# A change to a kernel

A Trainium2 kernel in raw Bass. Each change is traced through the code before it is run; then its result is given, and at the end why.

## The inputs

The reference program's inputs, by name, type and shape:

~~~text
L0_attn_a_x: float32 [4, 512, 256]
L0_attn_a_Wq: float32 [256, 1280]
L0_attn_a_Wdkv: float32 [256, 64]
L0_attn_a_Wkr: float32 [256, 64]
L0_attn_a_Wukv: float32 [64, 512]
L0_attn_a_Wo: float32 [256, 256]
L0_attn_b_residual: float32 [2, 256, 256]
L0_attn_b_W_in: float32 [256, 1344]
L0_attn_b_conv_w: float32 [768, 4]
L0_attn_b_conv_b: float32 [768]
L0_attn_b_A_log: float32 [64]
L0_attn_b_D: float32 [64]
L0_attn_b_dt_bias: float32 [64]
L0_attn_b_norm_w: float32 [512]
L0_attn_b_W_out: float32 [512, 256]
L0_attn_b_mup_vector: float32 [1344]
L0_ffn_W1: float32 [8, 256, 512]
L0_ffn_b1: float32 [8, 512]
L0_ffn_W2: float32 [8, 512, 512]
L0_ffn_b2: float32 [8, 512]
L0_ffn_W3: float32 [8, 512, 256]
L0_ffn_b3: float32 [8, 256]
L0_ffn_Wg: float32 [256, 8]
L0_ffn_bg: float32 [8]
~~~

## The kernel

This version passes the check below. Parts that the changes do not touch are left out, as marked.

~~~python
import itertools
from contextlib import ExitStack
import numpy as np
import concourse.bass as bass
from concourse import mybir
F32 = mybir.dt.float32
F16 = mybir.dt.float16
BF16 = mybir.dt.bfloat16
I32 = mybir.dt.int32
ALU = mybir.AluOpType
ACT = mybir.ActivationFunctionType
AX = mybir.AxisListType
ds = bass.ds
P = 128
B, S, D = 4, 512, 256
# ... lines 16 to 20 left out
HD = DH + DR
HALF = DR // 2
ATT_SCALE = float(HD) ** -0.5
# ... lines 24 to 34 left out
class Tensors:
    def __init__(self, nc, ctx, stage):
        self.nc, self.ctx, self.stage, self.sems = nc, ctx, stage, []
    def sb(self, name, shape, dt=F32):
        return self.ctx.enter_context(self.nc.sbuf_tensor(f"{self.stage}_{name}", shape, dt))
# ... lines 40 to 43 left out
        at = self.nc.sbuf_base + (-self.nc.sbuf_base) % 32
# ... lines 45 to 48 left out
    def sem(self, name):
        self.sems.append(self.ctx.enter_context(self.nc.semaphore(f"{self.stage}_{name}")))
        return self.sems[-1]
# ... lines 52 to 54 left out
    def clear(self):
        numbers = sorted(s.num for s in self.sems)
        with self.nc.Block() as block:
            @block.gpsimd
            def _(pool):
                start = numbers[0]
                for at, n in enumerate(numbers):
# ... lines 62 to 64 left out
def wait_alone(eng, sem, value, passed):
    eng.wait_ge(sem, value)
    eng.sem_inc(passed, 1)
class Chain:
    def __init__(self, eng, sem, passed=None):
        self.eng, self.sem, self.passed, self.base, self.n = eng, sem, passed, 0, 0
    def __call__(self, ins):
        self.n += 1
        ins.then_inc(self.sem, 1)
        if self.passed is None:
            self.eng.wait_ge(self.sem, self.base + self.n)
        else:
            wait_alone(self.eng, self.sem, self.base + self.n, self.passed)
# ... lines 78 to 84 left out
class SplitWeights:
    def __init__(self, t, parts):
        self.parts = parts
        self.staged = [t.sb(f"staged{i}", list(high.shape)) for i, (_, high, _) in enumerate(parts)]
# ... lines 89 to 95 left out
    def scalar(self, act, g):
        for i in self.split_at(g):
            act.wait_ge(self.loaded[i], 16)
            act.activation(whole(self.parts[i][1]), whole(self.staged[i]), ACT.Copy).then_inc(self.high_ready, 1)
# ... lines 100 to 106 left out
def layer_norm_stage(nc, stage, X, XTh, XTl, identf, make_alongside):
    G = NT // TB
    with ExitStack() as ctx:
# ... lines 110 to 114 left out
        bank = t.banks()
# ... lines 116 to 162 left out
        def _(act):
# ... lines 164 to 166 left out
            def normalise(g):
# ... lines 168 to 170 left out
                for i in range(1, TB):
                    n = g * TB + i
                    last = act.activation(ring[:, g % 2, i, :], X[:, n, :], ACT.Identity, scale=rs[:, n:n + 1], bias=shift[:, n:n + 1])
                last.then_inc(norm_act, 1)
            def copy_turned(g):
                for k in range(KD):
                    act.wait_ge(xpose_ready, g * KD + k + 1)
                    act.activation(XTh[:, k, tok(g)], bank[g % 2 * KD + k][:, :], ACT.Copy).then_inc(high_ready, 1)
# ... lines 179 to 194 left out
                if g >= 2:
                    pe.wait_ge(low_ready, KD * (g - 1))
                for k in range(KD):
                    for i in range(TB):
                        ins = pe.transpose(bank[g % 2 * KD + k][:, i * P:(i + 1) * P], ring[:, g % 2, i, k * P:(k + 1) * P],
                                           identf[:, :])
                    ins.then_inc(xpose_ready, 1)
        @block.sync
        def _(sp):
            alongside.sync(sp)
        @block.gpsimd
        def _(pool):
            alongside.gpsimd(pool)
def constants_stage(nc, x, cos, sin, X, identf, identb, upper_neg, cosT, sinT):
    with ExitStack() as ctx:
        t = Tensors(nc, ctx, "const")
        loaded, cleared, made = t.sem("loaded"), t.sem("cleared"), t.sem("made")
        block = t.block()
        @block.sync
        def _(sp):
            sp.dma_start(X[:, :, :], x.rearrange("b (t p) d -> p (b t) d", p=P)).then_inc(loaded, 16)
            sp.dma_start(cosT[:, :], cos).then_inc(loaded, 16)
            sp.dma_start(sinT[:, :], sin).then_inc(loaded, 16)
            sp.wait_ge(loaded, 48)
        @block.gpsimd
        def _(pool):
            pool.memset(identf[:, :], 0.0).then_inc(cleared, 1)
            pool.memset(upper_neg[:, :], 0.0).then_inc(cleared, 1)
            pool.wait_ge(cleared, 2)
            pool.affine_select(out=identf[:, :], in_=identf[:, :], compare_op=ALU.not_equal, fill=1.0, base=0,
                               pattern=[[-1, P]], channel_multiplier=1).then_inc(made, 1)
            pool.affine_select(out=upper_neg[:, :], in_=upper_neg[:, :], compare_op=ALU.is_ge, fill=-1e30, base=0,
                               pattern=[[-1, P]], channel_multiplier=1).then_inc(made, 1)
            pool.wait_ge(made, 2)
            pool.tensor_copy(identb[:, :], identf[:, :]).then_inc(made, 1)
            pool.wait_ge(made, 3)
def attention_stage(nc, X, XTh, XTl, weights, identf, identb, upper_neg, cosT, sinT, ffn_w, split_w, nope, xn_rows):
    (wrh, wrl), (wxh, wxl), (wuh, wul), (woh, wol) = weights
    QN_AT, LAT_AT, KR_AT = 0, NH * DH, NH * DH + LAT
    NG, NPR = B * NH, B * NH // 2
    QK = DR + 3 * DH
    with ExitStack() as ctx:
        t = Tensors(nc, ctx, "att")
        Q, KB = t.sb("Q", [P, NH, 2, S], F16), t.sb("KB", [P, NH, S], F16)
# ... lines 239 to 244 stand in the diff
        vh, vl = v[:, :, :, :, 0, :], v[:, :, :, :, 1, :]
        both = t.sb("both", [P, TB, DH])
        prob = t.sb("prob", [P, 2, 10 * P])
        pth, ptl = t.sb("pth", [P, 2, 10 * P], F16), t.sb("ptl", [P, 2, 10 * P], F16)
        nmax = t.sb("nmax", [P, 2, TB])
        rinv = t.sb("rinv", [P, TB])
        O = t.sb("O", [P, 2, TB, D])
        oTh, oTl = t.sb("oTh", [P, KD, S], F16), t.sb("oTl", [P, KD, S], F16)
        zeros = t.sb("zeros", [1, D])
        piece, halves = t.sb("piece", [P, 2, PIECE]), t.sb("halves", [P, 2, 2, PIECE], F16)
        bank = t.banks()
        sem = t.sem
# ... lines 257 to 262 stand in the diff
        pT_ready, pT_high, pT_low = sem("pT_ready"), sem("pT_high"), sem("pT_low")
        out_ready, inverted, out_copied = sem("out_ready"), sem("inverted"), sem("out_copied")
        passed, zeros_made, rows_cleared, ones_made = sem("passed"), sem("zeros_made"), sem("rows_cleared"), sem("ones_made")
        piece_in, piece_out = [[sem(f"piece_{what}{i}") for i in range(2)] for what in ("in", "out")]
        nope_out, nope_in = {n: sem(f"{n}_out") for n in ("qn", "kn")}, [sem(f"nope_in{i}") for i in range(2)]
        piece_high, piece_low = sem("piece_high"), sem("piece_low")
        block = t.block()
        units = [(2, [(3, 0)]), (3, [(2, 0)]), (4, [(1, 0), (0, 2 * P)])]
        p_at = {3: 0, 2: 4 * P, 1: 7 * P, 0: 9 * P}
        chunks = [(0, 4 * P), (4 * P, 3 * P), (7 * P, 3 * P)]
        START = [("qn", 0), ("lat", 0), ("kn", 0), ("kr", 0), ("pair", 0), ("pair", 1), ("v", 0)]
        def job_at(g):
            b, h = divmod(g, NH)
            if h % 2 == 0:
                pr = g // 2 + 2
                return ("pair", pr) if pr < NPR else None
            name = {1: "oT", 3: "op", 5: "lat", 7: "qn", 9: "kn", 11: "kr", 13: "v"}.get(h)
            n = b - 1 if h < 5 else b + 1
            return (name, n) if name and 0 <= n < B else None
        done = START + [job_at(g) for g in range(NG) if job_at(g)] + [("oT", B - 1), ("op", B - 1)]
        nth = {job: n for n, job in enumerate(done)}
        nth_second = {job: n for n, job in enumerate(j for j in done if j[0] != "lat")}
        ropes = [j for j in done if j[0] in ("pair", "kr")]
        turn = {job: n for n, job in enumerate(ropes)}
        def wait_drained(eng, job):
            eng.wait_ge(first_drained, nth[job] + 1)
            if job in nth_second:
                eng.wait_ge(second_drained, nth_second[job] + 1)
        def moved_by(pr):
            return 16 * 4 * (pr // 2 + 1)
        HALF_IN = 16 * 7
        @block.sync
        def _(sp):
            sp.wait_ge(zeros_made, 1)
            sp.dma_start(xn_rows[0:1, :], zeros[:, :]).then_inc(rows_cleared, 16)
            def load(n):
                e, q = divmod(n, PIECES)
                sp.dma_start(piece[:, n % 2, :], ffn_w[e, q, :, :]).then_inc(piece_in[n % 2], 16)
            def store(n):
                e, q = divmod(n, PIECES)
                sp.wait_ge(piece_low, n + 1)
                sp.dma_start(split_w[e, :, :].rearrange("p (x n) -> p x n", x=2)[:, :, q * PIECE:(q + 1) * PIECE],
                             halves[:, n % 2, :, :]).then_inc(piece_out[n % 2], 16)
            def put_nope(job):
# ... lines 307 to 310 left out
                for x, part in enumerate((qnh, qnl) if what == "qn" else (knh, knl)):
                    sp.dma_start(nope[what == "kn", x, :, :].rearrange("(t p) n -> p t n", p=P), part[:, :, :]).then_inc(nope_out[what], 16)
            def get_nope(job, half):
# ... lines 314 to 318 left out
                for r, x in enumerate((0, 0, 1) if what == "qn" else (0, 1, 0)):
                    rows = slice(DR + r * DH, DR + (r + 1) * DH)
                    to = Q[rows, heads, 1, :] if what == "qn" else KB[rows, heads, :]
                    sp.dma_start(to, nope[what == "kn", x, half * P:(half + 1) * P, :].rearrange("(h d) n -> d h n", d=DH)
                                 ).then_inc(nope_in[half], 16)
            def get_keys(b, half):
                heads = slice(half * NH // 2, (half + 1) * NH // 2)
                sp.wait_ge(rope_low, turn["kr", b] + 1)
                sp.dma_start(KB[0:DR, heads, :], krl[:, :].unsqueeze(1).broadcast_to([DR, NH // 2, S])).then_inc(nope_in[half], 16)
            def assemble(pr):
# ... lines 329 to 331 left out
                sp.wait_ge(rope_high, turn["pair", pr] + 1)
                for x in range(2):
                    rows = slice(x * DR, (x + 1) * DR)
                    sp.dma_start(Q[0:DR, 2 * p + x, :, :], pair[rows, pr % 2, 0, :].unsqueeze(1).broadcast_to([DR, 2, S])
                                 ).then_inc(moved[pr % 2], 16)
                sp.wait_ge(rope_low, turn["pair", pr] + 1)
                for x in range(2):
                    rows = slice(x * DR, (x + 1) * DR)
                    sp.dma_start(Q[DR:2 * DR, 2 * p + x, 0, :], pair[rows, pr % 2, 1, :]).then_inc(moved[pr % 2], 16)
# ... lines 341 to 358 left out
                if b + 1 < B:
                    if h == 9:
                        put_nope(("qn", b + 1))
                    if h == 11:
                        put_nope(("kn", b + 1))
                        get_nope(("qn", b + 1), 0)
                    if h == 13:
                        get_keys(b + 1, 0)
                        get_nope(("kn", b + 1), 0)
                if g % 2:
                    n = g // 2
                    store(n)
                    if n + 2 < NE * PIECES:
                        load(n + 2)
            for i in range(2):
                sp.wait_ge(piece_out[i], 16 * (NE * PIECES // 2))
            sp.wait_ge(rows_cleared, 16)
        @block.tensor
        def _(pe):
            def project(out, wh, wl, at, width, b):
                tok = slice(b * S, (b + 1) * S)
                for k in range(KD):
                    ins = product3(pe, out, (wh[:, k, at:at + width], wl[:, k, at:at + width]), (XTh[:, k, tok], XTl[:, k, tok]),
                                   k == 0, k == KD - 1)
                return ins
            def values(x):
                for i in (2 * x, 2 * x + 1):
                    ins = product3(pe, bank[x][:, (i % 2) * D:(i % 2 + 1) * D],
                                   (ckh[:, i * P:(i + 1) * P], ckl[:, i * P:(i + 1) * P]), (wuh[:, D:], wul[:, D:]), True, True)
                return ins
            def turn_output(b, k):
                for i in range(TB):
                    ins = pe.transpose(bank[k][:, i * P:(i + 1) * P], O[:, b % 2, i, k * P:(k + 1) * P], identf[:, :])
                return ins
            def project_output(x):
                for i in (2 * x, 2 * x + 1):
                    for k in range(KD):
                        tok = slice(i * P, (i + 1) * P)
                        ins = product3(pe, bank[x][:, (i % 2) * D:(i % 2 + 1) * D], (oTh[:, k, tok], oTl[:, k, tok]),
                                       (woh[:, k, :], wol[:, k, :]), k == 0, k == KD - 1)
                return ins
            def keys(x):
                return product3(pe, bank[x][:, :], (wuh[:, x * P:(x + 1) * P], wul[:, x * P:(x + 1) * P]),
                                (ckh[:, :], ckl[:, :]), True, True)
# ... lines 403 to 410 stand in the diff
                if what in ("kn", "v"):
                    wait_drained(pe, ("lat", n))
                if what == "oT":
                    pe.wait_ge(out_copied, (n + 1) * NH)
                if what == "op":
                    wait_drained(pe, ("oT", n))
            def first_half(job):
                if job is None:
                    return
                what, n = job
                wait_inputs(job)
                if nth[job]:
                    pe.wait_ge(first_drained, nth[job])
                if what == "pair":
                    ins = project(bank[0][:, :], wrh, wrl, n % (NH // 2) * P, P, n // (NH // 2))
                elif what == "kr":
                    ins = project(bank[0][:, :], wxh, wxl, KR_AT, P, n)
                elif what == "lat":
                    ins = project(bank[0][0:LAT, :], wxh, wxl, LAT_AT, LAT, n)
                elif what == "qn":
                    ins = project(bank[0][:, :], wxh, wxl, QN_AT, P, n)
                elif what == "kn":
                    ins = keys(0)
                elif what == "v":
                    ins = values(0)
                elif what == "oT":
                    ins = turn_output(n, 0)
                else:
                    ins = project_output(0)
                ins.then_inc(first_ready, 1)
            def second_half(job):
                if job is None or job[0] == "lat":
                    return
                what, n = job
                wait_inputs(job)
                if nth_second[job]:
                    pe.wait_ge(second_drained, nth_second[job])
                if what in ("pair", "kr"):
                    ins = turn_half(job)
                elif what == "qn":
                    ins = project(bank[1][:, :], wxh, wxl, QN_AT + P, P, n)
                elif what == "kn":
                    ins = keys(1)
                elif what == "v":
                    ins = values(1)
                elif what == "oT":
                    ins = turn_output(n, 1)
                else:
                    ins = project_output(1)
                ins.then_inc(second_ready, 1)
            def scores(g, u):
                b, h = divmod(g, NH)
                if u == 0 and g % 2 == 0:
                    pe.wait_ge(moved[g // 2 % 2], moved_by(g // 2))
                    pe.wait_ge(rope_high, turn["kr", b] + 1)
                    pe.wait_ge(nope_in[h // (NH // 2)], HALF_IN * (b + 1))
                if g >= 1:
                    pe.wait_ge(prob_ready, 3 * (g - 1) + u + 1)
                bk, tiles = units[u]
                for i, at in tiles:
# ... lines 471 to 497 left out
                        pe.matmul(bank[7][:, out_at:out_at + 2 * (DH + 1)], pth[:, g % 2, at:at + P],
                                  v[:, b % 2, j, h, :, :].rearrange("p x d -> p (x d)"), start=j == 0, stop=False)
                        ins = pe.matmul(bank[7][:, out_at:out_at + DH + 1], ptl[:, g % 2, at:at + P], v[:, b % 2, j, h, 0, :],
                                        start=False, stop=j == i)
                ins.then_inc(out_ready, 1)
            first_half(START[0])
            for job, following in zip(START, START[1:] + [None]):
                first_half(following)
                second_half(job)
            for u in range(3):
                scores(0, u)
            for g in range(NG):
                job, more = job_at(g), g + 1 < NG
                transpose_probs(g, 0)
                transpose_probs(g, 1)
                if more:
                    scores(g + 1, 0)
                first_half(job)
                if g >= 1:
                    weigh_values(g - 1)
                if more:
                    scores(g + 1, 1)
                transpose_probs(g, 2)
                if more:
                    scores(g + 1, 2)
                second_half(job)
            weigh_values(NG - 1)
            for job in (("oT", B - 1), ("op", B - 1)):
                first_half(job)
                second_half(job)
        @block.scalar
        def _(act):
            def probs(g, u):
                bk, tiles = units[u]
                act.wait_ge(max_ready, 3 * g + u + 1)
                for i, at in tiles:
                    n = (i + 1) * P
                    ins = act.activation(prob[:, g % 2, p_at[i]:p_at[i] + n], bank[bk][:, at:at + n], ACT.Exp,
                                         bias=nmax[:, g % 2, i:i + 1])
                ins.then_inc(prob_ready, 1)
            def high_probs(g, c):
                at, n = chunks[c]
                act.wait_ge(pT_ready, 3 * g + c + 1)
                act.activation(pth[:, g % 2, at:at + n], bank[5 + (3 * g + c) % 2][:, 0:n], ACT.Copy).then_inc(pT_high, 1)
# ... lines 542 to 549 stand in the diff
                if x == 0:
                    act.wait_ge(first_ready, nth[job] + 1)
                else:
                    act.wait_ge(second_ready, nth_second[job] + 1)
                if what in ("qn", "kn") and n:
                    act.wait_ge(nope_out[what], 32 * n)
                if what == "lat":
                    act.activation(ckh[:, :], bank[0][0:LAT, :], ACT.Copy).then_inc(lat_high, 1)
                elif what == "qn":
                    act.activation(qnh[:, x, :], bank[x][:, :], ACT.Copy).then_inc(qn_high, 1)
                elif what == "kn":
                    act.activation(knh[:, x, :], bank[x][:, :], ACT.Copy, scale=ATT_SCALE).then_inc(kn_high, 1)
                elif what == "v":
                    act.activation(vh[:, n % 2, 2 * x:2 * x + 2, :, 0:DH],
# ... lines 564 to 569 stand in the diff
                act.wait_ge(second_ready, nth_second[job] + 1)
                if what == "kr":
                    ins = act.activation(KA[:, n % 2, :], bank[1][:, :], ACT.Copy)
                else:
                    if n >= 2:
                        act.wait_ge(moved[n % 2], moved_by(n - 2))
                    ins = act.activation(pair[:, n % 2, 0, :], bank[1][:, :], ACT.Copy)
                ins.then_inc(rope_high, 1)
                if r >= 2:
                    act.wait_ge(rope_low, r - 1)
                act.activation(rope[:, r % 2, :], bank[1][:, :], ACT.Copy).then_inc(second_drained, 1)
            for job in START:
                high_half(job, 0)
                high_half(job, 1)
            probs(0, 0)
            probs(0, 1)
            for g in range(NG):
                job, last, more = job_at(g), job_at(g - 1) if g else None, g + 1 < NG
                high_probs(g, 0)
                probs(g, 2)
                if last:
                    high_half(last, 1)
                high_probs(g, 1)
                if more:
                    probs(g + 1, 0)
                if job:
                    high_half(job, 0)
                high_probs(g, 2)
                if more:
                    probs(g + 1, 1)
            for x in range(2):
                high_half(("oT", B - 1), x)
        @block.vector
        def _(dve):
            halves_of = lambda a: a[:, :].rearrange("p (b x r) -> p b x r", x=2, r=HALF)
            for x in range(2):
                dve.tensor_scalar(halves_of(swap)[:, :, x, :], halves_of(identf)[:, :, 1 - x, :], -1.0, None, ALU.mult).then_inc(swap_made, 1)
            dve.memset(zeros[:, :], 0.0).then_inc(zeros_made, 1)
            dve.memset(vh[:, :, :, :, DH:DH + 1], 1.0).then_inc(ones_made, 1)
            dve.memset(vl[:, :, :, :, DH:DH + 1], 0.0).then_inc(ones_made, 1)
            def maxima(g, u):
                bk, tiles = units[u]
                dve.wait_ge(score_ready, 3 * g + u + 1)
                for i, at in tiles:
                    ins = dve.tensor_reduce(nmax[:, g % 2, i:i + 1], bank[bk][:, at:at + (i + 1) * P], AX.X, ALU.max,
                                            negate=True)
                ins.then_inc(max_ready, 1)
            def low_probs(g, c):
                at, n = chunks[c]
                dve.wait_ge(pT_high, 3 * g + c + 1)
                dve.tensor_tensor(ptl[:, g % 2, at:at + n], bank[5 + (3 * g + c) % 2][:, 0:n], pth[:, g % 2, at:at + n],
                                  ALU.subtract).then_inc(pT_low, 1)
            def outputs(g):
                at = g % 2 * 2 * P
                return bank[7][:, at:at + TB * 2 * (DH + 1)].rearrange("p (i x d) -> p i x d", x=2, d=DH + 1)
            def invert_sums(g):
                dve.wait_ge(out_ready, g + 1)
                dve.reciprocal(rinv[:, :].unsqueeze(2), outputs(g)[:, :, 0, DH:DH + 1]).then_inc(inverted, 1)
                dve.tensor_copy(both[:, :, :], outputs(g)[:, :, 1, 0:DH]).then_inc(inverted, 1)
                dve.wait_ge(inverted, 3 * g + 2)
                dve.tensor_tensor(both[:, :, :], outputs(g)[:, :, 0, 0:DH], both[:, :, :], ALU.add).then_inc(inverted, 1)
            def normalise(g):
                b, h = divmod(g, NH)
                dve.wait_ge(inverted, 3 * g + 3)
                dve.tensor_tensor(O[:, b % 2, :, h * DH:(h + 1) * DH], both[:, :, :],
                                  rinv[:, :].unsqueeze(2).broadcast_to([P, TB, DH]), ALU.mult).then_inc(out_copied, 1)
            def drain(job, x):
# ... lines 637 to 658 stand in the diff
                    dve.wait_ge(lat_high, n + 1)
                    ins = dve.tensor_tensor(ckl[:, :], bank[0][0:LAT, :], ckh[:, :], ALU.subtract)
                elif what == "qn":
                    dve.wait_ge(qn_high, 2 * n + x + 1)
                    ins = dve.tensor_tensor(qnl[:, x, :], bank[x][:, :], qnh[:, x, :], ALU.subtract)
                elif what == "kn":
                    dve.wait_ge(kn_high, 2 * n + x + 1)
                    ins = dve.scalar_tensor_tensor(knl[:, x, :], bank[x][:, :], ATT_SCALE, knh[:, x, :], ALU.mult,
                                                   ALU.subtract)
                elif what == "v":
                    dve.wait_ge(v_high, 2 * n + x + 1)
                    tiles = slice(2 * x, 2 * x + 2)
                    ins = dve.tensor_tensor(vl[:, n % 2, tiles, :, 0:DH], bank[x][:, :].rearrange("p (i h d) -> p i h d", i=2, d=DH),
                                            vh[:, n % 2, tiles, :, 0:DH], ALU.subtract)
                else:
                    dve.wait_ge(oT_high, 2 * n + x + 1)
                    ins = dve.tensor_tensor(oTl[:, x, :], bank[x][:, :], oTh[:, x, :], ALU.subtract)
                ins.then_inc(second_drained if x else first_drained, 1)
            for job in START:
                drain(job, 0)
                drain(job, 1)
            for u in range(3):
                maxima(0, u)
            for g in range(NG):
                job, last, more = job_at(g), job_at(g - 1) if g else None, g + 1 < NG
                low_probs(g, 0)
                if more:
                    maxima(g + 1, 0)
                if last:
                    drain(last, 1)
                low_probs(g, 1)
                if g >= 1:
                    invert_sums(g - 1)
                if more:
                    maxima(g + 1, 1)
                if g >= 1:
                    normalise(g - 1)
                if job:
                    drain(job, 0)
                low_probs(g, 2)
                if more:
                    maxima(g + 1, 2)
            invert_sums(NG - 1)
            normalise(NG - 1)
            for job in (("oT", B - 1), ("op", B - 1)):
                for x in range(2):
# ... lines 705 to 710 stand in the diff
                    return
                r = turn[job]
                wait_alone(pool, rope_high, r + 1, passed)
                wait_alone(pool, second_drained, nth_second[job] + 1, passed)
                if what == "kr":
                    if n:
                        for half in range(2):
                            wait_alone(pool, nope_in[half], HALF_IN * n, passed)
                    ins = pool.tensor_tensor(krl[:, :], rope[0:DR, r % 2, :], KA[0:DR, n % 2, :], ALU.subtract)
                else:
                    ins = pool.tensor_tensor(pair[:, n % 2, 1, :], rope[:, r % 2, :], pair[:, n % 2, 0, :], ALU.subtract)
                ins.then_inc(rope_low, 1)
            def high_piece(n):
                wait_alone(pool, piece_in[n % 2], 16 * (n // 2 + 1), passed)
                if n >= 2:
                    wait_alone(pool, piece_out[n % 2], 16 * (n // 2), passed)
                pool.tensor_copy(halves[:, n % 2, 0, :], piece[:, n % 2, :]).then_inc(piece_high, 1)
            def low_piece(n):
                wait_alone(pool, piece_high, n + 1, passed)
# ... lines 730 to 740 stand in the diff
def ffn_stage(nc, stage, ins, X, split_w, xn_rows, y_rows, row_moves, c, out, split_in):
    G, C = NT // TB, UNITS
    PAIR = TOPK * NT
    identf = c["identf"]
    with ExitStack() as ctx:
        t = Tensors(nc, ctx, stage)
        sb, sem = t.sb, t.sem
        w_at = t.slab("w_at", NE * 2 * WCOLS * 2)
        W = t.at("W", [P, NE * 2 * WCOLS], F16, w_at)
        back = t.at("back", [P, TOPK * G, TB, D], F32, w_at)
        b12, b3b = sb("b12", [P, 2, NE * KH]), sb("b3b", [P, NE, D])
        wg, bg = sb("wg", [P, KD, NE]), sb("bg", [P, NE])
        wgh, wgl = sb("wgh", [P, KD, NE], F16), sb("wgl", [P, KD, NE], F16)
        first = t.slab("first", NT * D * 4)
        XN = t.at("XN", [P, NT, D], F32, first)
        h = [t.at(f"h{n}", [P, KH, ST], F32, first + n * KH * ST * 4) for n in range(2)]
        split_at = first + 2 * KH * ST * 4
        hh = [t.at(f"hh{n}", [P, KH, ST], F16, split_at + n * KH * ST * 4) for n in range(2)]
        hl = [t.at(f"hl{n}", [P, KH, ST], F16, split_at + n * KH * ST * 4 + KH * ST * 2) for n in range(2)]
        second = t.slab("second", 2 * KD * S * 4)
        XTh, XTl = (t.at(n, [P, 2, KD, S], F16, second + i * 2 * KD * S * 2) for i, n in enumerate(("XTh", "XTl")))
        in_row = t.at("in_row", [P, PAIR, P], F16, second)
        xs = t.at("xs", [P, 2, 2, D], F32, second)
        xTh, xTl = sb("xTh", [P, KD, ST], F16), sb("xTl", [P, KD, ST], F16)
        y = sb("y", [P, 2, 2, D])
        stats, mv = sb("stats", [P, NT, 6]), sb("mv", [P, NT, 2])
        sd, rs, shift = sb("sd", [P, NT]), sb("rs", [P, NT]), sb("shift", [P, NT])
        grid, two = [P, NT, NE], [P, TOPK, NT, NE]
        expert_m8, keep, apart = sb("expert_m8", grid), sb("keep", [P, NE, NT]), sb("apart", [P, 2, NE])
        tile_start, before, ones = sb("tile_start", [P, NTILE]), sb("before", [P, P], BF16), sb("ones", [P, P], BF16)
        rows16, cols16 = sb("rows16", [P, P], F16), sb("cols16", [P, C], F16)
        token_f = sb("token_f", [P, NT])
        logit, prob, same, rest = (sb(n, grid) for n in ("logit", "prob", "same", "rest"))
        mask, both = sb("mask", two), sb("both", grid, BF16)
        col = sb("col", [P, NT])
        counts, running, begin = sb("counts", [P, NE, NT]), sb("running", [P, NE, NT]), sb("begin", [P, 2, NE])
        filled_i, sizes_i = sb("filled_i", [P, NE], I32), sb("sizes_i", [P, 2, NE], I32)
        sizes, ends, jump = sb("sizes", [P, 2, NE]), sb("ends", [P, 2, NE]), sb("jump", [P, NE])
        where, picked = sb("where", grid), sb("picked", two)
        slot_f, slot_i = sb("slot_f", [P, PAIR]), sb("slot_i", [P, PAIR], I32)
        col_f, row_f = sb("col_f", [P, PAIR]), sb("row_f", [P, PAIR])
        at_col = sb("at_col", [P, PAIR, C], F16)
        second_f, place_f, spare_f = sb("second_f", [P, C]), sb("place_f", [P, C]), sb("spare_f", [P, C])
        from_rows, to_rows = sb("from_rows", [P, C], I32), sb("to_rows", [P, C], I32)
# ... lines 785 to 787 left out
        bank = t.banks()
# ... lines 789 to 811 left out
        def units_of(j, par):
            return sum(units(i) for i in range(par, j + 1, 2))
# ... lines 814 to 824 left out
        def _(sp):
# ... lines 826 to 836 left out
            for j in range(NTILE):
# ... lines 838 to 840 left out
                if j == 0:
                    halves = lambda a: a.rearrange("p (x n) -> p x n", x=2)
                    to, src = halves(tile_weights(0)), halves(src)
                    sp.dma_start(to[:, :, 0:W2_AT], src[:, :, 0:W2_AT]).then_inc(first_in, 16)
                    sp.wait_ge(xs_loaded[0], 32)
                    sp.dma_start(to[:, :, W2_AT:], src[:, :, W2_AT:]).then_inc(weights[0], 16)
# ... lines 847 to 908 left out
        def _(pe):
            def turn(g):
# ... lines 911 to 928 left out
            turn(0)
            for g in range(G):
                if g + 1 < G:
                    turn(g + 1)
# ... lines 933 to 1004 left out
        def _(act):
            def normalise(g):
                act.wait_ge(scale_ready, g + 1)
                for n in range(g * TB + 1, g * TB + TB):
                    ins_ = act.activation(XN[:, n, :], X[:, n, :], ACT.Identity, scale=rs[:, n:n + 1], bias=shift[:, n:n + 1])
                ins_.then_inc(norm_act, 1)
            def copy_turned(g):
                if g >= 2:
                    act.wait_ge(logits_ready, g - 1)
                for k in range(KD):
                    act.wait_ge(xpose_ready, g * KD + k + 1)
                    act.activation(XTh[:, g % 2, k, :], bank[g % 2 * KD + k][:, :], ACT.Copy).then_inc(xt_high, 1)
# ... lines 1017 to 1022 left out
            for g in range(G):
# ... lines 1024 to 1026 left out
                if g == 0:
                    act.wait_ge(loaded, 32)
                    act.activation(wgh[:, :, :], wg[:, :, :], ACT.Copy).then_inc(wg_high, 1)
# ... lines 1030 to 1043 left out
            def high_in(j):
                act.wait_ge(xT_ready, j + 1)
                n = width(j)
                act.activation(xTh[:, :, 0:n], bank[0][:, 0:KD * n].rearrange("p (k n) -> p k n", k=KD), ACT.Copy).then_inc(xT_high, 1)
# ... lines 1048 to 1061 left out
            for g in range(G):
                act.wait_ge(back_loaded[G + g], 16)
                for n in range(TB):
                    ins_ = act.activation(back[:, G + g, n, :], back[:, G + g, n, :], ACT.Copy,
                                          scale=gate[:, 1, g * TB + n:g * TB + n + 1])
# ... lines 1067 to 1246 left out
class SplitProjection:
# ... lines 1248 to 1290 left out
    def scalar(self, act, j):
        if j in self.HIGH_AT:
            i = self.HIGH_AT.index(j)
            act.wait_ge(self.scaled, i + 1)
            act.activation(self.hi[:, :], self.w[:, :], ACT.Copy).then_inc(self.high, 1)
class SsmWeights:
    def __init__(self, t, ins, split, wih, wil, conv_w, conv_b, dt_bias, neg_a, d_col):
        self.ins, self.split, self.wih, self.wil, self.conv_w, self.conv_b = ins, split, wih, wil, conv_w, conv_b
# ... lines 1299 to 1301 left out
        ins, loaded = self.ins, self.loaded
# ... lines 1303 to 1321 left out
def ssm_project_stage(nc, XTh, XTl, weights, outs, identf, b_rows):
# ... lines 1323 to 1328 left out
    with ExitStack() as ctx:
        t = Tensors(nc, ctx, "proj")
        sb, sem = t.sb, t.sem
# ... lines 1332 to 1343 left out
        bank = t.banks()
        names = ("cleared a_exp a_ready dt_psum dt_read dt_exp dt_u dt_done da_done ft_done suffix_done steps hi_done lo_done "
                 "conv_psum copied tapped silu z_psum z_done xt_psum xt_done b_psum b_done g_psum g_done "
                 "turn_psum turned pieces b_stored ordered pool_ordered passed").split()
# ... lines 1348 to 1354 left out
        def _(pe):
# ... lines 1356 to 1396 left out
            def turn_x(b, late):
                pe.wait_ge(s["silu"], (b + 1) * CB)
                if b == 2:
                    pe.wait_ge(s["turned"], 2 * PAIRS)
                if b == 3:
                    pe.wait_ge(s["turned"], 4 * PAIRS)
# ... lines 1403 to 1411 left out
            def turn_by_heads(rows, before, chunks_read):
                pe.wait_ge(s["xt_done"], 2 + chunks_read)
                pe.wait_ge(s["turned"], before)
# ... lines 1415 to 1420 left out
            def turn_carried():
                pe.wait_ge(s["turned"], PAIRS)
# ... lines 1423 to 1426 left out
            def spread_ends(par):
                pe.wait_ge(s["turned"], 3 * PAIRS)
# ... lines 1429 to 1437 left out
            for b in range(B):
                for c in range(XB):
# ... lines 1440 to 1442 left out
                    elif c:
# ... lines 1444 to 1469 left out
        def _(act):
# ... lines 1471 to 1476 left out
            act.activation(e, e, ACT.Exp, scale=-1.0).then_inc(s["dt_exp"], 1)
            act.activation(neg_a[:, :], neg_a[:, :], ACT.Exp).then_inc(s["a_exp"], 1)
            act.activation(u, u, ACT.Relu).then_inc(s["dt_u"], 1)
            def first_tap(N):
# ... lines 1481 to 1484 left out
                act.activation(taps[:, n % 3, :], bank[n % 3][:, :], ACT.Copy, scale=conv_w[:, ORDER[n], SK - 1:SK]).then_inc(s["copied"], 1)
            def silu(N):
# ... lines 1487 to 1493 left out
                elif n == 1:
# ... lines 1495 to 1506 left out
            def keep_x(b, i):
                act.wait_ge(s["xt_psum"], b * TB + i + 1)
                act.activation(dtx[:, b * TB + i, :], bank[5 + i % 2][:, :], ACT.Copy).then_inc(s["xt_done"], 1)
            def keep_by_heads(out, first):
                for r in range(PAIRS):
                    act.wait_ge(s["turn_psum"], first + r + 1)
                    act.activation(out[:, 2 * r:2 * r + 2, :, :].rearrange("p b i (a h) -> p b (i a) h", a=2),
                                   bank[5 + r][:, :].rearrange("p (c b h) -> p b c h", b=2, c=2 * TB), ACT.Copy).then_inc(s["turned"], 1)
            def decay_rows(par):
                chunks = TB - par
                for r in range(PAIRS):
                    act.wait_ge(s["turn_psum"], (3 + par) * PAIRS + r + 1)
                    act.activation(dec[:, 2 * r:2 * r + 2, par::2, :],
                                   bank[5 * (1 - par) + r][:, 0:chunks * P].rearrange("p (i b h) -> p b i h", i=chunks, b=2),
                                   ACT.Copy).then_inc(s["turned"], 1)
            first_tap(0)
            first_tap(1)
            for N in range(NB):
# ... lines 1525 to 1538 left out
                if n == 1:
# ... lines 1540 to 1542 left out
                    act.activation(Bt[:, :, :].rearrange("p i n -> p (i n)"), bank[7][:, :], ACT.Copy).then_inc(s["b_done"], 1)
                if n == 2:
                    act.wait_ge(s["g_psum"], b + 1)
                    act.activation(G[:, b, :], bank[7][:, :], ACT.Copy).then_inc(s["g_done"], 1)
                if (b, n) == (2, 0):
                    act.wait_ge(s["dt_done"], 1)
                    act.wait_ge(s["a_ready"], 1)
                    act.activation(dA, dT, ACT.Exp, scale=neg_a[:, :]).then_inc(s["da_done"], 1)
                if (b, n) == (2, 2):
                    keep_by_heads(dtt, 0)
                if (b, n) == (2, 4):
                    for r in range(PAIRS):
                        act.wait_ge(s["turn_psum"], PAIRS + r + 1)
                        for x in range(2):
                            ins = act.activation(
                                Ftok[:, r * S:(r + 1) * S].rearrange("p (j k x h) -> p x j k h", k=16, x=2, h=2)[:, x, :, :, :],
                                bank[5 + r][:, :].rearrange("p (j x k h) -> p x j k h", k=16, x=2, h=2)[:, x, :, :, :], ACT.Copy)
                        ins.then_inc(s["turned"], 1)
# ... lines 1561 to 1615 left out
        def _(pool):
            link = Chain(pool, s["pool_ordered"], s["passed"])
            def scale_x(b):
                wait_alone(pool, s["xt_psum"], (b + 1) * TB, s["passed"])
# ... lines 1620 to 1624 left out
            wait_alone(pool, s["da_done"], 1, s["passed"])
            wait_alone(pool, s["turn_psum"], PAIRS, s["passed"])
# ... lines 1627 to 1636 left out
            wait_alone(pool, s["turned"], PAIRS, s["passed"])
            def weigh(n):
                wait_alone(pool, s["xt_done"], n + 3, s["passed"])
# ... lines 1640 to 1664 left out
def ssm_heads_stage(nc, ins, X, inputs, weights, identf, b_rows, d_col):
# ... lines 1666 to 1672 left out
    with ExitStack() as ctx:
        t = Tensors(nc, ctx, "ssm")
        sb, sem = t.sb, t.sem
# ... lines 1676 to 1686 left out
        bank = t.banks(3)
# ... lines 1688 to 1695 left out
        ones_done, sum_cleared, passed = sem("ones_done"), sem("sum_cleared"), sem("passed")
# ... lines 1697 to 1712 left out
        inters = {at: (0, q) for q, at in enumerate((8, 10, 13, 15))}
        for b in range(1, B):
            updates |= {PAIRS_B * (b - 1) + 16 + 2 * c: (b, c) for c in range(NC - 1)}
            inters |= {PAIRS_B * b + at: (b, q) for q, at in enumerate((-2, 2, 6, 9))}
        finishes = {PAIRS_B * b + at: (b, q) for b in range(B)
                    for q, at in enumerate((13 if b == 0 else 11, 19, 27, 35 if b + 1 < B else 34))}
# ... lines 1719 to 1847 left out
        def _(act):
            def window(p):
# ... lines 1850 to 1855 left out
                for x in range(2):
                    ins = act.activation(windows[half(x), p % WINDOWS, :, (2 * x + h) * SP_:(2 * x + h + 1) * SP_],
                                         chunks[half(x), :, at:at + SP_], ACT.Copy)
                ins.then_inc(window_done, 1)
            def keep_decay(b, q):
# ... lines 1861 to 1864 left out
                act.activation(carried[:, :], bank[2][:, CH:], ACT.Copy).then_inc(decay_kept, 1)
# ... lines 1866 to 1869 left out
            def root(b):
# ... lines 1871 to 1874 left out
                act.activation(sd[:, :], ssum[:, :], ACT.Sqrt, scale=1.0 / SD, bias=eps[:, :]).then_inc(sd_done, 1)
# ... lines 1876 to 1879 left out
            act.activation(pick(SH // 4, SH // 2), hot(SH // 4, SH // 2), ACT.Copy, scale=UNSCALE).then_inc(more_picks, 1)
            act.activation(FTh[:, :, :], FT[:, :, :], ACT.Copy, scale=1.0 / UNSCALE).then_inc(ft_high, 1)
            for p in range(LAST):
                if WINDOWS <= p < NP:
                    window(p)
                if p == 2:
                    for bb in range(2):
                        for x in range(2):
                            at = bb * SH + x * SH // 2
                            ins = act.activation(
                                select[:, bb * XB:(bb + 1) * XB, :].rearrange("p q (g x h r) -> p x (q g) h r", x=2, h=2, r=SP_)[:, x, :, :, :],
                                identf[:, at:at + SH // 2].rearrange("p (k h) -> p k h", h=2).unsqueeze(3).broadcast_to([P, 16, 2, SP_]),
                                ACT.Copy, scale=UNSCALE)
# ... lines 1893 to 1895 left out
                if p in (24, 26, 28, 30, 40, 42, 44, 46):
                    q = p % 8 // 2
                    x = skip[:, (2 + (p >= 40)) * XB + q, :]
                    act.activation(x, x, ACT.Copy, scale=d_col[:, q:q + 1]).then_inc(x_scaled, 1)
# ... lines 1900 to 2003 left out
        def _(pool):
            def mult(p):
                b = p // PAIRS_B
                wait_alone(pool, scan_done, p + 1, passed)
                pool.tensor_tensor(slots[p % RING], slots[p % RING], G[:, b, :], ALU.mult).then_inc(mult_done, 1)
            def weigh(b, i):
                n = b * TB + i
                if n >= 2:
                    wait_alone(pool, upd_psum, min((n - 2) // TB * (NC - 1) + 2 * ((n - 2) % TB) + 2, ((n - 2) // TB + 1) * (NC - 1)), passed)
                pool.tensor_tensor(per_head(edtx[:, n % 2, :, :].rearrange("p a d -> p (a d)")), per_head(dtx[:, n, :]), wide(Etok[:, b, i, :]),
                                   ALU.mult).then_inc(edtx_done, 1)
            def fade(b, c):
                wait_alone(pool, state_done, b * (NC - 1) + c, passed)
# ... lines 2017 to 2050 left out
def attention_layer(nc, ins, X, c, ffn_w, split_w, nope, xn_rows):
    with ExitStack() as ctx:
        t = Tensors(nc, ctx, "attw")
        identb, upper_neg = t.sb("identb", [P, P], BF16), t.sb("upper_neg", [P, P], BF16)
        cosT, sinT = t.sb("cosT", [P, S]), t.sb("sinT", [P, S])
        constants_stage(nc, ins["x"], ins["cos"], ins["sin"], X, c["identf"], identb, upper_neg, cosT, sinT)
        pair = lambda name, shape: (t.sb(name + "h", shape, F16), t.sb(name + "l", shape, F16))
        XTh, XTl = pair("XT", [P, KD, B * S])
        wr, wx = pair("wr", [P, KD, NH * DR]), pair("wx", [P, KD, NH * DH + LAT + 2 * DR])
        wu, wo = pair("wu", [LAT, NH * 2 * DH]), pair("wo", [P, KD, D])
# ... lines 2061 to 2065 left out
        attention_stage(nc, X, XTh, XTl, (wr, wx, wu, wo), c["identf"], identb, upper_neg, cosT, sinT, ffn_w,
# ... lines 2067 to 2128 left out
~~~

## The check

Each version is built for the chip and then run in the instruction-level simulator with its race detector on. The run must end, and the outputs must be finite and agree with the reference within bounds. A version can fail by a data race, a semaphore race, a deadlock, NaN or inf, wrong values, a read of memory that it has not written, or a refusal by the build. The simulator fills memory that was never written with NaN and refuses most reads of bytes that still belong to an earlier tile.

## Change 1, to the kernel above

~~~diff
--- before.py
+++ after.py
@@ -239,6 +239,7 @@
         KA, krl = t.sb("KA", [P, 2, S], F16), t.sb("krl", [DR, S], F16)
         turned, rope = t.sb("turned", [P, 2, 2, S]), t.sb("rope", [P, 2, S])
         pair, swap = t.sb("pair", [P, 2, 2, S], F16), t.sb("swap", [P, P])
+        raw = t.sb("raw", [P, 2, S])
         qnh, qnl, knh, knl = (t.sb(n, [P, 2, S], F16) for n in ("qnh", "qnl", "knh", "knl"))
         ckh, ckl = t.sb("ckh", [LAT, S], F16), t.sb("ckl", [LAT, S], F16)
         v = t.sb("v", [P, 2, TB, NH, 2, DH + 1], F16)
@@ -257,6 +258,7 @@
         first_ready, second_ready = sem("first_ready"), sem("second_ready")
         first_drained, second_drained = sem("first_drained"), sem("second_drained")
         swap_made, rope_high, rope_low = sem("swap_made"), sem("rope_high"), sem("rope_low")
+        sin_done, cos_done = sem("sin_done"), sem("cos_done")
         moved = [sem(f"moved{i}") for i in range(2)]
         lat_high, qn_high, kn_high, v_high, oT_high = (sem(n) for n in ("lat_high", "qn_high", "kn_high", "v_high", "oT_high"))
         score_ready, max_ready, prob_ready = sem("score_ready"), sem("max_ready"), sem("prob_ready")
@@ -403,8 +405,9 @@
             def turn_half(job):
                 at = turn[job] % 2
                 pe.wait_ge(swap_made, 2)
-                pe.wait_ge(first_drained, nth[job] + 1)
+                pe.wait_ge(sin_done, turn[job] + 1)
                 pe.matmul(bank[1][:, :], swap[:, :], turned[:, at, 1, :], start=True, stop=False)
+                pe.wait_ge(cos_done, turn[job] + 1)
                 return pe.matmul(bank[1][:, :], identf[:, :], turned[:, at, 0, :], start=False, stop=True)
             def wait_inputs(job):
                 what, n = job
@@ -542,8 +545,7 @@
             def high_half(job, x):
                 what, n = job
                 if what in ("pair", "kr"):
-                    if x:
-                        high_rope(job)
+                    high_rope(job) if x else copy_raw(job)
                     return
                 if what not in ("lat", "qn", "kn", "v", "oT") or (what == "lat" and x):
                     return
@@ -564,6 +566,13 @@
                                    bank[x][:, :].rearrange("p (i h d) -> p i h d", i=2, d=DH), ACT.Copy).then_inc(v_high, 1)
                 else:
                     act.activation(oTh[:, x, :], bank[x][:, :], ACT.Copy).then_inc(oT_high, 1)
+            def copy_raw(job):
+                what, n = job
+                r = turn[job]
+                act.wait_ge(first_ready, nth[job] + 1)
+                if r >= 2:
+                    act.wait_ge(second_ready, nth_second[ropes[r - 2]] + 1)
+                act.activation(raw[:, r % 2, :], bank[0][:, :], ACT.Copy, scale=ATT_SCALE if what == "kr" else 1.0).then_inc(first_drained, 1)
             def high_rope(job):
                 what, n = job
                 r = turn[job]
@@ -637,22 +646,18 @@
                 what, n = job
                 if what in ("lat", "pair", "kr") and x:
                     return
-                if what in ("pair", "kr", "op"):
+                if what in ("pair", "kr"):
+                    r = turn[job]
+                    dve.wait_ge(first_drained, nth[job] + 1)
+                    if r >= 2:
+                        dve.wait_ge(second_ready, nth_second[ropes[r - 2]] + 1)
+                    dve.tensor_tensor(turned[:, r % 2, 1, :], raw[:, r % 2, :], sinT[:, :], ALU.mult).then_inc(sin_done, 1)
+                    return
+                if what == "op":
                     if x == 0:
                         dve.wait_ge(first_ready, nth[job] + 1)
                     else:
                         dve.wait_ge(second_ready, nth_second[job] + 1)
-                if what in ("pair", "kr"):
-                    r = turn[job]
-                    if r >= 2:
-                        dve.wait_ge(second_ready, nth_second[ropes[r - 2]] + 1)
-                    for at, table in enumerate((cosT, sinT)):
-                        to = turned[:, r % 2, at, :]
-                        if what == "kr":
-                            ins = dve.scalar_tensor_tensor(to, bank[0][:, :], ATT_SCALE, table[:, :], ALU.mult, ALU.mult)
-                        else:
-                            ins = dve.tensor_tensor(to, bank[0][:, :], table[:, :], ALU.mult)
-                elif what == "op":
                     xt = X[:, n * TB + 2 * x:n * TB + 2 * x + 2, :].rearrange("p i d -> p (i d)")
                     ins = dve.tensor_tensor(xt, bank[x][:, :], xt, ALU.add)
                 elif what == "lat":
@@ -705,6 +710,15 @@
                     drain(job, x)
         @block.gpsimd
         def _(pool):
+            def cosine(job):
+                what, n = job
+                if what not in ("pair", "kr"):
+                    return
+                r = turn[job]
+                wait_alone(pool, first_drained, nth[job] + 1, passed)
+                if r >= 2:
+                    wait_alone(pool, second_ready, nth_second[ropes[r - 2]] + 1, passed)
+                pool.tensor_tensor(turned[:, r % 2, 0, :], raw[:, r % 2, :], cosT[:, :], ALU.mult).then_inc(cos_done, 1)
             def low_rope(job):
                 what, n = job
                 if what not in ("pair", "kr"):
@@ -730,11 +744,14 @@
                 pool.tensor_tensor(halves[:, n % 2, 1, :], piece[:, n % 2, :], halves[:, n % 2, 0, :],
                                    ALU.subtract).then_inc(piece_low, 1)
             for job in START:
+                cosine(job)
                 low_rope(job)
             for g in range(NG):
                 last = job_at(g - 1) if g else None
                 if last:
                     low_rope(last)
+                if job_at(g):
+                    cosine(job_at(g))
                 if g % 2 == 0:
                     high_piece(g // 2)
                     low_piece(g // 2)
~~~

### Trace

1. The hunks, in order.
 - New SBUF buffer `raw` [P, 2, S] F32, 4096 bytes per partition.
 - New semaphores `sin_done`, `cos_done`.
 - `turn_half` on PE: the `first_drained` wait becomes `sin_done` before the swap matmul and `cos_done` before the identity matmul (bank 1, `turned`).
 - `high_half` calls `copy_raw` for x=0 of a pair or kr job.
 - New `copy_raw` on ACT: reads bank 0, writes `raw[:, r % 2, :]`, increments `first_drained`.
 - `drain` on DVE: a rope job now reads `raw` and `sinT`, writes `turned[:, r % 2, 1, :]`, increments `sin_done` and returns. The op branch keeps its own waits.
 - New `cosine` on Pool: reads `raw` and `cosT`, writes `turned[:, r % 2, 0, :]`, increments `cos_done`.
 - Pool loops call `cosine` before `low_rope` in START, and after `low_rope(last)` in the g loop.

2. Space. The attention buffers that can be sized come to roughly 120 KiB, and X, XT, weights and tables to some 53 KiB. `piece` and `halves` depend on `PIECE`, whose definition is left out. About 208 KiB per partition is usable, so 4 KiB does not appear to reach the limit. Two more semaphores join several dozen in this stage, and `sem()` registers them for clearing.

3. Operand legality. `cosine` runs on Pool, which cannot access PSUM. Its operands `raw`, `cosT` and `turned` are all SBUF F32 at partition 0, so it is legal. `copy_raw` reads PSUM on ACT and writes SBUF, with a float scale as "kn" already uses. `cosT` is loaded in `constants_stage`, where SP waits `loaded` 48 before that stage's block ends.

4. Bank 0. PE `first_half` waits `first_drained >= nth[job]` before writing, and `copy_raw` waits `first_ready >= nth[job] + 1` before reading. For kr 0, nth is 3: PE writes after 3, ACT reads after `first_ready` 4, and pair 0 (nth 4) is written after ACT's increment to 4. DVE no longer reads bank 0 for a rope job, so no engine collides there.

5. Could `first_drained`, now incremented by both ACT and DVE, be met by a different increment? START gives qn, lat, kn (DVE: 1, 2, 3), kr, pair 0, pair 1 (ACT: 4, 5, 6), v (DVE: 7). DVE's increment to 7 needs `first_ready` 7, which PE gives only after waiting `first_drained` 6. ACT's increment to 4 needs `first_ready` 4, given after PE waited for 3. Every increment is therefore ordered behind the preceding one through PE. In the g loop the same two lines apply at each job, up to oT and op of batch 3. The suspicion closes.

6. First write and reuse of `raw`. DVE and Pool both wait `first_drained >= nth[job] + 1`, the increment attached to the ACT instruction that writes `raw`. Turns are kr 0 = 0, pair 0 = 1, pair 1 = 2. Turn 2 reuses slot 0, and ACT waits `second_ready >= nth_second[ropes[0]] + 1`, which is 3 (qn, kn, kr). That increment sits on the identity matmul of kr, issued after PE waited `sin_done` 1 and `cos_done` 1. Both readers of slot 0 have finished by then. A middle turn r follows the same chain through r−2.

7. Reuse of `turned`. Before turn 2, DVE and Pool each wait the same `second_ready` 3. The increment is on the second matmul of kr; the Trainium skill (TensorE: Matmul & The Clock Gate) states that matmuls start and end in program order, so the swap matmul has read its half too. DVE writes index 1 and Pool index 0, which are disjoint bytes. `sin_done` has only DVE as incrementer and `cos_done` only Pool, one per rope in turn order.

8. `turn_half` lost its `first_drained` wait. Before, that wait covered both halves of `turned`; now each matmul has the wait of its own producer. Bank 1 is still guarded by `second_drained >= nth_second[job]` in `second_half`. No PE instruction comes between the two matmuls except a wait, so the accumulation group stays whole.

9. START by hand for a deadlock. PE: first qn, first lat, second qn, first kn, first kr, second kn, first pair 0, second kr. ACT: qn halves, lat, kn halves, `copy_raw(kr)`, `high_rope(kr)`. First pair 0 needs `first_drained` 4, from `copy_raw(kr)`. Second kr needs `sin_done` 1 and `cos_done` 1; Pool's first working call is `cosine(kr)`. ACT then meets `second_ready` 3, and Pool's `low_rope(kr)` follows `rope_high` and `second_drained`. No cycle appears.

10. Middle trip, g = 12 in batch 0: job is pair 8, last is kr 1. PE issues `scores(13, 0)`, `first_half(pair)`, and `second_half` at the end. Pool does `low_rope(kr 1)` first: it needs `rope_high`, given by ACT's `high_half(last, 1)` before `copy_raw`. It also needs `nope_in` at 112 for both halves; PE already waited for that in `scores(8, 0)` for half 1 and `scores(0, 0)` for half 0. Pool then runs `cosine(pair 8)` once ACT has copied. ACT's copy stands after `probs(13, 0)`, and PE has issued `first_half` without needing a later ACT step. DVE's `drain(job, 0)` follows `normalise(11)`, whose `weigh_values(11)` PE issues between the two halves. No cycle.

11. Does the piece traffic close one? PE at g = 12 now needs Pool past `high_piece(5)` (g = 10). Its `piece_in` comes from `load(5)` in SP's loop 7, and `piece_out` from `store(3)` in the same loop. `store(3)` needs `low_piece(3)`, Pool g = 6, which now also follows `cosine` of g = 6. All of these lie several trips earlier. The full placing of `assemble` in SP's loop is left out, but a pair is scored only three PE trips or so after its job, and the store before that point depends on no later PE trip.

12. Last trips. `job_at` yields no pair beyond `NPR - 1`, so ACT, DVE, PE and Pool skip the same g. Final oT and op take the old paths: the op branch retains its `first_ready` and `second_ready` waits, and its increment at the end of `drain`. Each rope job gives exactly one `first_drained` increment, because `drain` returns early.

13. Values. For kr, `raw` holds x·ATT_SCALE in F32, then times cos or sin, the same order of products as before. For pairs the scale is 1.0.

14. Weighing. No step left a fault open. The riskiest new access is the overwrite of `raw[:, r % 2, :]` while Pool may still read it; the `second_ready` wait in `copy_raw`, behind PE's `pe.wait_ge(cos_done, turn[job] + 1)`, closes it. The remaining doubt is the space total and the left-out SP lines. The forecast is that the version passes.

Verdict before the run: it passes the check (chance of passing: 90 in 100).

### Result

The version passed the check. It also gave the right result on a Trainium2 chip.

## Why change 1 passed

A near version failed with a data race:

~~~text
PsumBankConflict: PSUM bank conflict (core 0): DVE READ(att_bank0) and the earlier Activation READ(att_bank0) both use PSUM bank 0, partitions 0-31, and nothing orders them: the earlier instruction is Activation instruction #34 and engine DVE is only synchronized with Activation instructions through #33.
Prior Instruction I-5167 : ACT Activation wait:S[att_first_ready]>=4 out=[dt.float32@att_raw_set:[[1024, 128], [1, 512]]] in=[dt.float32@att_bank0_set:[[512, 128], [1, 512]], 0, 0.11180339887498948, 0] func=ActivationFunctionType.Copy  update:S[att_raw_ready]++1
[cut]
~~~

From that version to this one (the hunks that bear on the fault; 4 others are left out):

~~~diff
--- before.py
+++ after.py
@@ -573,6 +572,6 @@
                 act.wait_ge(first_ready, nth[job] + 1)
                 if r >= 2:
-                    act.wait_ge(cos_done, r - 1)
-                act.activation(raw[:, r % 2, :], bank[0][:, :], ACT.Copy, scale=ATT_SCALE if what == "kr" else 1.0).then_inc(raw_ready, 1)
+                    act.wait_ge(second_ready, nth_second[ropes[r - 2]] + 1)
+                act.activation(raw[:, r % 2, :], bank[0][:, :], ACT.Copy, scale=ATT_SCALE if what == "kr" else 1.0).then_inc(first_drained, 1)
             def high_rope(job):
                 what, n = job
@@ -648,19 +647,16 @@
                 if what in ("lat", "pair", "kr") and x:
                     return
-                if what in ("pair", "kr", "op"):
+                if what in ("pair", "kr"):
+                    r = turn[job]
+                    dve.wait_ge(first_drained, nth[job] + 1)
+                    if r >= 2:
+                        dve.wait_ge(second_ready, nth_second[ropes[r - 2]] + 1)
+                    dve.tensor_tensor(turned[:, r % 2, 1, :], raw[:, r % 2, :], sinT[:, :], ALU.mult).then_inc(sin_done, 1)
+                    return
+                if what == "op":
                     if x == 0:
                         dve.wait_ge(first_ready, nth[job] + 1)
                     else:
                         dve.wait_ge(second_ready, nth_second[job] + 1)
-                if what in ("pair", "kr"):
-                    r = turn[job]
-                    if r >= 2:
-                        dve.wait_ge(second_ready, nth_second[ropes[r - 2]] + 1)
-                    to = turned[:, r % 2, 1, :]
-                    if what == "kr":
-                        ins = dve.scalar_tensor_tensor(to, bank[0][:, :], ATT_SCALE, sinT[:, :], ALU.mult, ALU.mult)
-                    else:
-                        ins = dve.tensor_tensor(to, bank[0][:, :], sinT[:, :], ALU.mult)
-                elif what == "op":
                     xt = X[:, n * TB + 2 * x:n * TB + 2 * x + 2, :].rearrange("p i d -> p (i d)")
                     ins = dve.tensor_tensor(xt, bank[x][:, :], xt, ALU.add)
~~~

The change could most easily have broken at bank 0. ACT and DVE both work on a rope job's projection, ACT there and DVE on its SBUF copy `raw`, and the Trainium skill's PSUM page counts two engines reading one bank and quadrant at once as a collision, reads against reads included.

The near version broke exactly this. Its `copy_raw` and its DVE `drain` both started from `first_ready`, and `drain` still read `bank[0]`. The message names ACT I-5167, `wait:S[att_first_ready]>=4`, scale 0.1118, writing `att_raw`. That is the kr copy, since `nth` of kr 0 is 3. The DVE read is named only by bank; it is likely the kr `scalar_tensor_tensor` with `sinT`.

Here `drain` reads `raw[:, r % 2, :]` after `dve.wait_ge(first_drained, nth[job] + 1)`, which the ACT copy itself increments. ACT is thus the only reader of bank 0 for a rope job. In the kernel before the change DVE alone read it there.

PE overwrites bank 0 only after `pe.wait_ge(first_drained, nth[job])`, so that increment also covers the next projection. Reuse of `raw` and `turned` two turns later is held by `second_ready`, which PE gives only behind `sin_done` and `cos_done`.

The bank rule comes from the skill page and the message; the ordering comes from the code.

The trace in hindsight. The forecast was right. Step 4 decided it: DVE no longer reads bank 0 for a rope job, and PE and ACT are ordered there through `first_ready` and `first_drained`. Steps 6 and 7 close the reuse of `raw` and `turned`. Step 2 left the space total open because `PIECE` is not printed, and step 11 rested partly on left-out `assemble` placement; the pass settles both for the build and the simulator, and the chip run gave the right result.

To carry over. When an added engine takes a copy of a PSUM bank that another engine still reads, check that the two reads are ordered or that the second moves to the SBUF copy. A shared ready semaphore orders each against the producer but not against the other.
